# A change to a kernel

A Trainium2 kernel in raw Bass. Each change is traced through the code before it is run; then its result is given, and at the end why.

## The inputs

From the reference program:

~~~python
kernel_name = 'mk_xattn_ffn_d4_seqx_r8_3eec24'
~~~

The reference program's inputs, by name, type and shape:

~~~text
x: float32 [4, 256, 256]
ctx_2048: float32 [4, 1601, 256]
mask_BxS2_bk0: bool [4, 1601]
L0_ffn_gate_w: float32 [32, 256]
L0_ffn_w_gate_proj: float32 [32, 96, 256]
L0_ffn_w_up_proj: float32 [32, 96, 256]
L0_ffn_w_down_proj: float32 [32, 256, 96]
L1_xattn_decay: float32 []
L1_xattn_W_in: float32 [256, 256]
L1_xattn_b_in: float32 [256]
L1_xattn_W_out: float32 [256, 256]
L1_xattn_b_out: float32 [256]
L1_xattn_gamma: float32 [256]
L1_xattn_beta: float32 [256]
L1_ffn_gate_w: float32 [8, 256]
L1_ffn_router_bias: float32 [8]
L1_ffn_W1: float32 [8, 256, 176]
L1_ffn_W3: float32 [8, 256, 176]
L1_ffn_W2: float32 [8, 176, 256]
L1_ffn_sw1: float32 [352, 256]
L1_ffn_sw3: float32 [352, 256]
L1_ffn_sw2: float32 [256, 352]
L2_xattn_wq: float32 [256, 2048]
L2_xattn_wk: float32 [256, 512]
L2_xattn_wv: float32 [256, 512]
L2_xattn_wo: float32 [2048, 256]
L2_xattn_wk_ctx: float32 [256, 512]
L2_xattn_wv_ctx: float32 [256, 512]
L2_xattn_q_norm_w: float32 [128]
L2_xattn_k_norm_w: float32 [128]
L2_ffn_Wr: float32 [256, 4]
L2_ffn_br: float32 [4]
L2_ffn_Wg: float32 [4, 256, 1024]
L2_ffn_Wu: float32 [4, 256, 1024]
L2_ffn_Wd: float32 [4, 1024, 256]
L3_xattn_Wq: float32 [256, 256]
L3_xattn_Wk: float32 [256, 256]
L3_xattn_Wv: float32 [256, 256]
L3_ffn_w_gate: float32 [1024, 256]
L3_ffn_w_up: float32 [1024, 256]
L3_ffn_w_down: float32 [256, 1024]
~~~

## The kernel

This version passes the check below. Parts that the changes do not touch are left out, as marked.

~~~python
from contextlib import ExitStack
import numpy as np
import concourse.bass as bass
from concourse import mybir
F32 = mybir.dt.float32
F32R = mybir.dt.float32r
BF16 = mybir.dt.bfloat16
F16 = mybir.dt.float16
U8 = mybir.dt.uint8
ACT = mybir.ActivationFunctionType
ALU = mybir.AluOpType
AX = mybir.AxisListType
P = 128
B, S, D = 4, 256, 256
DC = D // P
TB = S // P
NT = B * TB
NTOK = B * S
M = 1601
MC = -(-M // P)
ML = M - (MC - 1) * P
BANK = 512
# ... lines 23 to 25 left out
BIG = 1e30
LOWEST = -3.0e38
MOE = {"L0": (32, 96, 0), "L1": (8, 176, 352), "L2": (4, 1024, 0)}
QH, KH, HD = 16, 4, 128
REP = QH // KH
# ... lines 31 to 43 left out
    def then(self, engine, instruction):
        instruction.then_inc(self.sem, 1)
        self.done += 1
        value = self.base + self.done
        engine.wait_ge(self.sem, value if self.i is None else self.i * self.per + value)
# ... lines 49 to 53 left out
def program(nc, t, out):
    with ExitStack() as stack:
# ... lines 56 to 59 left out
        def sb(name, shape, dt=F32, scope=stack):
            return scope.enter_context(nc.sbuf_tensor(name, shape, dt))
        psum = stack.enter_context(nc.psum_tensor("psum", [P, 8 * BANK], F32))
        def bank(n, width=BANK, at=0):
            return psum[:, n * BANK + at:n * BANK + at + width]
# ... lines 65 to 67 left out
        ident = sb("ident", [P, P])
        identb = sb("identb", [P, P], BF16)
        identh = sb("identh", [P, P], F16)
        half_power = sb("half_power", [P, 2 * HD])
        zerob = sb("zerob", [1, BANK], BF16)
# ... lines 73 to 80 left out
        decay_total = sb("decay_total", [P, 1])
        r_earlier = sb("r_earlier", [P, 8, 8])
# ... lines 83 to 89 stand in the diff
        x_upd = sem("x_upd")
        ln_stats, ln_mv, ln_veps, ln_rstd = sem("ln_stats"), sem("ln_mv"), sem("ln_veps"), sem("ln_rstd")
        xn_done = sem("xn_done")
        xT_ps = sem("xT_ps")
        xT_cp = sem("xT_cp")
        xT_lo = sem("xT_lo")
# ... lines 96 to 102 stand in the diff
        def norm_plan(transposed, split):
            at = dict(norm_count, transposed=transposed, split=split)
# ... lines 105 to 135 left out
        def norm_tensor(pe, at):
            for n in range(NT):
                pe.wait_ge(xn_done, NT * at["k"] + n + 1)
                for c in range(DC):
                    last_t = pe.transpose(bank(2 * c + n // 4, P, (n % 4) * P),
                                          xn[:, n, c * P:(c + 1) * P], ident[:, :])
                if n % 4 == 3:
                    last_t.then_inc(xT_ps, 1)
        def norm_scalar(act, at):
            dst = xhi if at["split"] else xT
            for q in range(4):
                hf, c = q // 2, q % 2
                act.wait_ge(xT_ps, at["ps"] + hf + 1)
                act.activation(dst[:, c, hf * HALF:(hf + 1) * HALF], bank(2 * c + hf),
                               ACT.Copy).then_inc(xT_cp, 1)
# ... lines 151 to 195 left out
        def l0x_scalar(act):
# ... lines 197 to 200 left out
            with act.Fori(0, B // 2) as i:
                for s in range(2):
                    n = i * 2 + s
                    act.activation(l0_xb[s][:, :, :], xT[:, :, bass.ds(n * S, S)], ACT.Copy)\
# ... lines 205 to 209 left out
                    for k in range(TB):
                        for q in range(TG):
                            act.wait_ge(l0_T, (i * 4 + 2 * s + k) * TG + q + 1)
                            if q < TG - 1:
                                ins = act.activation(l0_pt[k][:, 4 * q:4 * q + 4, :], bank(4 + q % 2), ACT.Copy)
                            else:
                                ins = act.activation(l0_pt[k][0:ML, MC - 1, :], bank(4 + q % 2, P)[0:ML, :], ACT.Copy)
                            ins.then_inc(l0_ptd, 1)
        def l0x_vector(v):
            v.wait_ge(decay_sig, 1)
            v.wait_ge(consts, NCONST)
# ... lines 221 to 223 left out
            with v.Fori(0, B // 2) as i:
                dve_steps.enter(i, 2 * (5 + 2 * TB))
                for s in range(2):
                    n = i * 2 + s
                    v.wait_ge(c_land[s], 64 * (i + 1))
                    dve_steps.then(v, v.tensor_scalar(c_bias[s][:, :], c_mask[s][:, :], 16 * BIG, -16 * BIG,
                                                      ALU.mult, ALU.add))
                    dve_steps.then(v, v.tensor_reduce(l0_top[:, :], c_bias[s][:, :], AX.X, ALU.max))
                    dve_steps.then(v, v.tensor_scalar(c_any[s][:, :], l0_top[:, :], -1.0, None, ALU.is_ge))
# ... lines 233 to 255 left out
        def l0x_tensor(pe):
            with pe.Fori(0, B // 2) as i:
                for s in range(2):
                    pe.wait_ge(c_land[s], 64 * (i + 1))
                    pe.wait_ge(l0_xbd, i * 2 + s + 1)
                    for k in range(TB):
                        pe.wait_ge(l0_masked, i * 4 + 2 * s + k)
                        for a in range(0, M, BANK):
                            z = min(a + BANK, M)
# ... lines 265 to 268 left out
                    for k in range(TB):
                        tile = i * 4 + 2 * s + k
                        pe.wait_ge(l0_exp, tile + 1)
                        for q in range(TG):
                            if q >= 2:
                                pe.wait_ge(l0_ptd, tile * TG + q - 1)
                            for j in range(4 * q, min(4 * q + 4, MC)):
                                r = chunk_rows(j)
                                mm = pe.transpose(bank(4 + q % 2, P, (j % 4) * P)[0:r, :],
                                                  l0_p[k][:, j * P:j * P + r], ident[:, :])
# ... lines 279 to 286 left out
        def constants_pool(g):
            for tile in (ident, identb, identh):
                pool_steps.then(g, g.memset(tile[:, :], 0.0))
                g.affine_select(out=tile[:, :], in_=tile[:, :], compare_op=ALU.not_equal, fill=1.0,
                                base=0, pattern=[[-1, P]], channel_multiplier=1).then_inc(consts, 1)
# ... lines 292 to 299 stand in the diff
                            base=0, pattern=[[0, REP], [1, P]], channel_multiplier=-1).then_inc(consts, 1)
            pool_steps.then(g, g.memset(r_earlier[:, :, :], 1.0))
            g.affine_select(out=r_earlier[:, :, :], in_=r_earlier[:, :, :], compare_op=ALU.is_gt, fill=0.0,
# ... lines 303 to 349 left out
        def three(pe, dst, lhs, rhs, start, stop):
            pe.matmul(dst, lhs[0], rhs[0], start=start, stop=False)
            pe.matmul(dst, lhs[0], rhs[1], start=False, stop=False)
            return pe.matmul(dst, lhs[1], rhs[0], start=False, stop=stop)
        moe_plan = {}
        def moe_prepare(name, index, layer):
            experts, hidden, shared = MOE[name]
            plan = {"ln": norm_plan(True, True), "index": index, "n": moe_chunks(name), "experts": experts,
                    "slots": experts + (shared > 0), "x_at": X_AT[layer],
                    "pairs": sum(moe_chunks(m) for m in list(MOE)[:index])}
# ... lines 360 to 376 left out
        def moe_pool(g, name):
            p = moe_plan[name]
            pairs = p["n"] // 2
            for hf in range(2):
                m0 = p["pairs"] + hf * pairs
                with g.Fori(0, pairs) as i:
                    pool_steps.enter(i, 4)
                    for s in range(2):
# ... lines 385 to 387 left out
                        pool_steps.then(g, g.tensor_tensor(w_hi_gu[s][:, :], gu, ones[:, 0:1].to_broadcast([P, 2 * D]), ALU.mult))
# ... lines 389 to 392 left out
                        pool_steps.then(g, g.tensor_tensor(w_hi_d[s][:, :], d, ones[:, 0:1].to_broadcast([P, D]), ALU.mult))
                        g.tensor_tensor(w_lo_d[s][:, :], d, w_hi_d[s][:, :].bitcast(F32), ALU.subtract)\
                            .then_inc(w_d[s], 1)
                pool_steps.leave(pairs)
        def moe_scalar(act, name):
            p = moe_plan[name]
            norm_scalar(act, p["ln"])
            k, E = p["index"], p["experts"]
            for hf in range(2):
                act.wait_ge(r_logT, 2 * k + hf + 1)
                act.activation(r_logsT[0:E, hf * HALF:(hf + 1) * HALF], bank(6 + hf)[0:E, :], ACT.Copy).then_inc(r_logTd, 1)
# ... lines 404 to 412 left out
            for hf in range(2):
# ... lines 414 to 419 left out
                for c in range(DC):
                    act.activation(e_out[:, c, :], bank(c), ACT.Copy).then_inc(e_outd, 1)
# ... lines 422 to 432 left out
        def moe_vector(v, name):
            p = moe_plan[name]
            k, E, n_slots = p["index"], p["experts"], p["slots"]
# ... lines 436 to 446 left out
            if name == "L0":
# ... lines 448 to 451 left out
                for n in range(NT):
                    ins = v.match_replace(b[:, n, :], r_top[:, n, :], log[:, n, :], -BIG)
# ... lines 454 to 515 left out
        def moe_tensor(pe, name):
            p = moe_plan[name]
            k, E, n3 = p["index"], p["experts"], 3 * p["slots"]
            norm_tensor(pe, p["ln"])
            def gate_up(s, pair, cols):
                pe.wait_ge(w_gu[s], pair + 1)
                pe.wait_ge(e_hd[s], pair)
                for at, dst in ((0, G_BANK), (D, U_BANK)):
                    for c in range(DC):
                        w = slice(at + c * P, at + (c + 1) * P)
                        three(pe, bank(dst[s]), (w_hi_gu[s][:, w], w_lo_gu[s][:, w]),
# ... lines 527 to 540 left out
            for hf in range(2):
                tok = slice(hf * HALF, (hf + 1) * HALF)
                for c in range(DC):
                    mm = three(pe, bank(6 + hf)[0:E, :], (r_whi[:, c, 0:E], r_wlo[:, c, 0:E]),
# ... lines 545 to 547 left out
            for n in range(NT):
                mm = pe.transpose(bank(5, E, n * E), r_logsT[0:E, n * P:(n + 1) * P], ident[0:E, 0:E])
# ... lines 550 to 552 left out
            for n in range(NT):
                mm = pe.transpose(bank(7).bitcast(BF16)[0:n3, n * P:(n + 1) * P],
                                  r_parts[:, n, 0:n3], identb[:, :])
# ... lines 556 to 559 left out
            for hf in range(2):
# ... lines 561 to 586 left out
                for n in range(NT // 2):
                    for c in range(DC):
                        if n == 0:
                            pe.wait_ge(e_outd, 4 * k + 2 * hf + c + 1)
                        mm = pe.transpose(bank((3, 5)[n // 2], P, (n % 2) * D + c * P),
                                          e_out[:, c, n * P:(n + 1) * P], ident[:, :])
# ... lines 593 to 637 left out
        def l1x_tensor(pe):
# ... lines 639 to 652 left out
            for b in range(B):
                for c in range(DC):
                    mm = pe.matmul(bank(2 + b // 2, P, (b % 2) * D + c * P), l1_wide[:, c, b, :], ident[:, :],
# ... lines 656 to 660 left out
        KC = MC + TB
        KG = -(-KC // 4)
        MX = M + S
        U = REP * TB
        QW = REP * P
        TURNS = B * KH
        l2_ctx = sb("l2_ctx", [P, DC, M], F32, l2)
        l2_w = sb("l2_w", [P, DC, 4 * HD + REP * HD], F32, l2)
        l2_wo = sb("l2_wo", [P, QH, D], F32, l2)
        l2_xb = sb("l2_xb", [P, DC, S], F32, l2)
        l2_kraw = [sb(f"l2_kraw{n}", [P, 4, HD], F32, l2) for n in range(2)]
        l2_kn = [sb(f"l2_kn{n}", [P, 4, HD], F32, l2) for n in range(2)]
        l2_ra = sb("l2_ra", [P, TB, HD], F32, l2)
        l2_rb = sb("l2_rb", [P, TB, HD], F32, l2)
        l2_q = sb("l2_q", [P, TB, REP, HD], F32, l2)
        l2_qa = sb("l2_qa", [P, TB, REP, HD], F32, l2)
        l2_qb = sb("l2_qb", [P, TB, REP, HD], F32, l2)
        l2_vhi = [sb(f"l2_vhi{s}", [P, KC, HD], F32R, l2) for s in range(2)]
        l2_vlo = [sb(f"l2_vlo{s}", [P, KC, HD], F32R, l2) for s in range(2)]
        l2_kThi = [sb(f"l2_kThi{s}", [P, MX + 1], F32R, l2) for s in range(2)]
        l2_kTlo = [sb(f"l2_kTlo{s}", [P, MX + 1], F32R, l2) for s in range(2)]
# ... lines 682 to 685 left out
        l2_phi = [sb(f"l2_phi{n}", [P, QW], F32R, l2) for n in range(3)]
        l2_plo = [sb(f"l2_plo{n}", [P, QW], F32R, l2) for n in range(3)]
        l2_rec = [sb(f"l2_rec{k}", [P, REP], F32, l2) for k in range(TB)]
# ... lines 689 to 695 left out
        l2_kms, l2_krs = sb("l2_kms", [P, KG, 4], F32, l2), sb("l2_krs", [P, KG, 4], F32, l2)
        l2_qms, l2_qrs = sb("l2_qms", [P, U], F32, l2), sb("l2_qrs", [P, U], F32, l2)
        l2_qsq, l2_ksq = sb("l2_qsq", [P, U], F32, l2), sb("l2_ksq", [P, KG, 4], F32, l2)
        l2_mx4, l2_mx = sb("l2_mx4", [P, U, KG], F32, l2), sb("l2_mx", [P, U], F32, l2)
        l2_ones = sb("l2_ones", [P, P], F32R, l2)
        l2.close()
        (l2_cland, l2_wland, l2_pland, l2_proj, l2_qc, l2_kvc, l2_vl, l2_ksqd, l2_kmsd, l2_krsd, l2_qmsd, l2_qrsd,
         l2_knd, l2_kxd, l2_qnd, l2_kT, l2_kTh, l2_kTl, l2_qT, l2_qTh, l2_qTl, l2_near, l2_far, l2_top, l2_mT, l2_md, l2_s, l2_e,
         l2_lo, l2_accd, l2_pv, l2_sum, l2_inv, l2_o, l2_y) = (sem(n) for n in (
             "l2_cland l2_wland l2_pland l2_proj l2_qc l2_kvc l2_vl l2_ksqd l2_kmsd l2_krsd l2_qmsd l2_qrsd "
             "l2_knd l2_kxd l2_qnd l2_kT l2_kTh l2_kTl l2_qT l2_qTh l2_qTl l2_near l2_far l2_top l2_mT l2_md l2_s l2_e "
             "l2_lo l2_accd l2_pv l2_sum l2_inv l2_o l2_y").split())
        STEPS = [(k, j) for k in range(TB) for j in range(MC + k + 1)]
        NS = len(STEPS)
        TILE_END = [max(c for c in range(NS) if STEPS[c][0] == k) for k in range(TB)]
# ... lines 711 to 724 stand in the diff
        PV_AT = [TILE_END[0] + 2, 1]
        SUM_AT = [21, 1]
        Y_AT = [(26, 28), (3, 5)]
        def max_pieces(c):
            return [(k, h, q) for k, q, first, n in SEARCH_AT.get(c, []) for h in range(first, first + n)]
# ... lines 730 to 735 stand in the diff
                SHARED.append(("project", c))
            SHARED += [("search", SEARCH.index(piece)) for piece in max_pieces(c)]
        def shared_bank(slot, kind, i):
# ... lines 739 to 745 stand in the diff
            if not (isinstance(count, int) and count <= 0):
                engine.wait_ge(semaphore, count)
        def ahead(c, by, g, n):
            return (g, c + by) if c + by < NS else (n, c + by - NS)
# ... lines 750 to 777 left out
        def l2x_pool(g_):
            def sums(g, c):
# ... lines 780 to 783 left out
                if j == 1:
                    need(g_, l2_sum, g * TB + (k - 1))
                g_.wait_ge(l2_e, g * (2 * NS) + 2 * (c + 1))
                first = l2_p[(c - 1) % 3] if j == 1 else l2_acc[k]
                if j > 1:
                    g_.wait_ge(l2_accd, g * NS + c)
                g_.tensor_tensor(l2_acc[k][0:r, :], first[0:r, :], l2_p[c % 3][0:r, :], ALU.add)\
                    .then_inc(l2_accd, 2 if j == 1 else 1)
            def turn(g, slot, n):
                for c in range(NS):
# ... lines 794 to 796 left out
                    if n is None:
                        continue
# ... lines 799 to 811 stand in the diff
        def l2x_scalar(act):
            norm_scalar(act, ln_l2x)
            act.preload_act_table(ACT.Exp)
            act.wait_ge(l2_pland, 16 * 6)
            def exp(g, c):
                k, j = STEPS[c]
                r = key_cols(j)[1]
                act.wait_ge(l2_s, g * NS + (c + 1))
                last = c - 3 if c >= 3 else NS - 2 + c if c < 2 else NS - 3
                done = (g * NS + last if c >= 3 else g * NS + (last - NS)) + 1
                need(act, l2_pv, done)
                need(act, l2_accd, done)
                src = bank(c % 3)[0:r, :]
                act.activation(l2_phi[c % 3][0:r, :], src, ACT.Exp).then_inc(l2_e, 1)
                act.activation(l2_p[c % 3][0:r, :], src, ACT.Exp).then_inc(l2_e, 1)
            def products(g, k):
                act.wait_ge(l2_pv, g * NS + (TILE_END[k] + 1))
                need(act, l2_y, (g * TB + k - TB + 1) * 2)
                act.activation(l2_oT[k][:, :], bank(3 + k), ACT.Copy).then_inc(l2_o, 1)
            def turn(g, slot, n):
                new = 1 - slot
                for c in range(NS):
                    if n is not None and c < TB:
                        act.wait_ge(l2_proj, n * NPROJ + (c + 1))
                        need(act, l2_qT, n * TB)
                        need(act, l2_qnd, n)
                        src = bank(shared_bank(new, "project", c))
                        act.activation(l2_q[:, c, :, :], src, ACT.Copy).then_inc(l2_qc, 1)
                        for h in range(REP):
# ... lines 841 to 853 stand in the diff
                        exp(at, step)
                    if g is not None and c == PV_AT[0]:
                        products(g, 0)
                    if g is not None and c == PV_AT[1] and not (isinstance(g, int) and g == 0):
# ... lines 858 to 874 stand in the diff
                                ins = act.activation(l2_kThi[new][:, M:MX], bank(7, S, M - a), ACT.Copy)
                            ins.then_inc(l2_kTh, 1)
                    for k in range(TB):
                        if c == QT_AT[k]:
                            act.wait_ge(l2_qT, n * TB + (k + 1))
                            act.activation(l2_qThi[new][:, k, :], bank(7), ACT.Copy).then_inc(l2_qTh, 1)
            l2_turns(act, turn)
# ... lines 882 to 890 stand in the diff
            for (own, other), w in ((rope_q, l2_qw), (rope_k, l2_kw)):
                for k in range(TB):
# ... lines 893 to 898 left out
            own, other = (r[:, :, :].unsqueeze(2).to_broadcast([P, TB, REP, HD]) for r in rope_q)
            def rest(g, c):
                k, j = STEPS[c]
                r = key_cols(j)[1]
                v.wait_ge(l2_e, g * (2 * NS) + 2 * (c + 1))
                v.tensor_tensor(l2_plo[c % 3][0:r, :], l2_p[c % 3][0:r, :], l2_phi[c % 3][0:r, :].bitcast(F32), ALU.subtract)\
                    .then_inc(l2_lo, 1)
            def inverse(g, k):
                v.wait_ge(l2_sum, g * TB + (k + 1))
                v.reciprocal(l2_rec[k][:, :], bank(7, REP)).then_inc(l2_inv, 1)
            def add_out(g, k, half):
# ... lines 910 to 913 left out
                for i in range(REP // 2):
                    h = half * (REP // 2) + i
                    ins = v.scalar_tensor_tensor(row, bank(7, D, i * D), l2_rec[k][:, h:h + 1], row, ALU.mult, ALU.add)
                    if i == 0:
# ... lines 918 to 924 stand in the diff
                v.wait_ge(l2_mT, g * TB + (k + 1))
                v.scalar_tensor_tensor(l2_m[slot][0:REP, k, :].rearrange("h (a n) -> h a n", a=REP),
                                       bank(7, P)[0:REP, :].unsqueeze(1).to_broadcast([REP, REP, P]), -1.0,
                                       ident[0:REP, 0:REP].unsqueeze(2).to_broadcast([REP, REP, P]), ALU.mult, ALU.mult)\
# ... lines 929 to 937 stand in the diff
                    i = SEARCH.index((k, h, q))
                    a, z = piece_cols(k, q)
                    v.wait_ge(l2_near, n * NM + (i + 1))
                    u = k * REP + h
                    v.tensor_reduce(l2_mx4[:, u, q:q + 1], bank(shared_bank(slot, "search", i), z - a), AX.X, ALU.max)\
                        .then_inc(l2_far, 1)
# ... lines 944 to 958 left out
                for k in range(TB):
                    if c == QT_AT[k]:
# ... lines 961 to 985 stand in the diff
                        if q == KG - 1:
                            ins = v.tensor_tensor(l2_kTlo[slot][:, M:MX], bank(7, S, M - a), l2_kThi[slot][:, M:MX].bitcast(F32),
                                                  ALU.subtract)
                        ins.then_inc(l2_kTl, 1)
            def turn(g, slot, n):
                for c in range(NS):
# ... lines 992 to 994 left out
                    if n is not None:
                        prepare(c, 1 - slot, n)
                        if c == TOP_AT:
                            tops(n, 0)
                        if c == M_AT:
                            shifts(n, 1 - slot, 0)
                    if g is not None:
                        if c == 0:
                            tops(g, 1)
                        if c == M1_AT:
                            shifts(g, slot, 1)
# ... lines 1006 to 1017 left out
        def l2x_tensor(pe):
            norm_tensor(pe, ln_l2x)
            def scores(g, slot, c):
                k, j = STEPS[c]
                a, r = key_cols(j)
                even = r + r % 2
# ... lines 1024 to 1030 stand in the diff
                keys = slice(a, a + even)
                if j == MC + k:
                    pe.matmul(dst, identb[:, :], causal_T[:, :, :].rearrange("p h n -> p (h n)"), start=True, stop=False)
                pe.matmul(dst, l2_ones[:, 0:even], l2_m[slot][:, k, :], start=(j < MC + k), stop=False)
                three(pe, dst, (l2_kThi[slot][:, keys], l2_kTlo[slot][:, keys]),
                      (l2_qThi[slot][:, k, :], l2_qTlo[slot][:, k, :]), False, True).then_inc(l2_s, 1)
# ... lines 1037 to 1049 stand in the diff
                    pe.wait_ge(x_upd, g * (2 * TB) + (X_AT[4] + 2))
                for h in range(REP):
                    mm = pe.matmul(bank(7, 1, h), l2_acc[k][:, h * P:(h + 1) * P], ones[:, 0:1], start=True, stop=True)
                mm.then_inc(l2_sum, 1)
            def output(g, k, half):
# ... lines 1055 to 1059 left out
                for i in range(REP // 2):
                    h = half * (REP // 2) + i
                    mm = pe.matmul(bank(7, D, i * D), l2_oT[k][:, h * P:(h + 1) * P],
                                   l2_wo[:, bass.ds((g % KH) * REP + h, 1), :].rearrange("p o d -> p (o d)"),
                                   start=True, stop=True)
                mm.then_inc(l2_y, 1)
            def maxima(g, k):
                pe.wait_ge(l2_top, g * TB + (k + 1))
                pe.transpose(bank(7, P)[0:REP, :], l2_mx[:, k * REP:(k + 1) * REP], ident[:, :]).then_inc(l2_mT, 1)
            def bank_free(kind, i, n):
                at = SHARED.index((kind, i)) - 2
                if at < 0:
                    need(pe, l2_far, n * NM)
                elif SHARED[at][0] == "search":
                    pe.wait_ge(l2_far, n * NM + (SHARED[at][1] + 1))
                elif SHARED[at][1] < TB:
                    pe.wait_ge(l2_qc, n * (NQC * TB) + NQC * (SHARED[at][1] + 1))
                else:
                    pe.wait_ge(l2_vl, n * KC + (SHARED[at][1] - TB + 1))
# ... lines 1079 to 1090 stand in the diff
                if c == 0:
                    pe.wait_ge(l2_wland, n * 16 + 16)
                    pe.wait_ge(l2_cland, (n // KH) * 32 + 32)
# ... lines 1094 to 1100 stand in the diff
                        elif j < MC:
                            lhs, cols = l2_ctx[:, d, j * P:j * P + chunk_rows(j)], slice(0, 2 * HD)
                            into = dst[0:chunk_rows(j), 0:2 * HD]
# ... lines 1104 to 1107 left out
            def prepare(c, slot, n):
                for k in range(TB):
                    if c == QT_AT[k]:
                        pe.wait_ge(l2_qnd, n + 1)
                        if k == 0:
                            need(pe, l2_md, n * TB)
                        else:
                            pe.wait_ge(l2_qTl, n * TB + k)
# ... lines 1116 to 1133 stand in the diff
                    pieces = max_pieces(c) if n is not None else []
                    if n is not None:
# ... lines 1136 to 1149 stand in the diff
                        if c == SUM_AT[1] and later:
                            sums(g - 1, 1)
# ... lines 1152 to 1158 left out
                        if c == SUM_AT[0]:
                            if n is not None:
                                pe.wait_ge(l2_kTl, (n + 1) * KG)
                            sums(g, 0)
                    if c == M_AT and n is not None:
                        if g is not None:
                            pe.wait_ge(l2_inv, g * TB + 1)
                        else:
                            pe.wait_ge(l2_kTl, (n + 1) * KG)
# ... lines 1168 to 1174 left out
                    if n is not None:
                        prepare(c, 1 - slot, n)
# ... lines 1177 to 1255 left out
        def l3x_pool(g):
            g.wait_ge(x_upd, X_AT[6])
            def stage(b, n, parity, before):
                need(g, l3_vsd, n + b * NG)
# ... lines 1260 to 1283 left out
        def l3x_scalar(act):
            norm_scalar(act, ln_l3x)
            act.preload_act_table(ACT.Exp)
            def pair(b, i, new, last):
                if b is None:
                    return
                for c in range(C3):
                    act.wait_ge(l3_s, i * C3 + (b * (NP * C3) + c + 1))
                    act.activation(l3_p[ring[c]][:, :], psum[:, (c % 2) * 2 * BANK:(c % 2 + 1) * 2 * BANK], ACT.Exp,
# ... lines 1293 to 1370 left out
        def l3x_tensor(pe):
            pe.wait_ge(l3_wland, 32)
            def project(new, i, m, context, last):
# ... lines 1374 to 1379 left out
                need(pe, l3_kvd, k * 2)
# ... lines 1381 to 1385 left out
            def turn(b, new, i, m):
# ... lines 1387 to 1390 left out
                else:
                    need(pe, l3_Td, k)
# ... lines 1393 to 1407 left out
            def values(b, i, c):
                a, j = c // MC, c % MC
                if j == 0:
                    pe.wait_ge(l3_vsd, i * 2 + (b * NG + a + 1))
                pe.wait_ge(l3_e, i * C3 + (b * (NP * C3) + c + 1))
                for h in range(HG):
                    mm = pe.matmul(bank(4 + a, S)[h * 32:(h + 1) * 32, :], l3_vs[a][:, j, h, :],
                                   l3_p[ring[c]][:, h * S:(h + 1) * S], start=(j == 0), stop=(j == MC - 1))
                mm.then_inc(l3_pv, 1)
            def out(b, i, a, new, last):
# ... lines 1418 to 1424 left out
                for k in range(TB):
                    mm = pe.transpose(bank(7, P, k * P), l3_o[a][:, k * P:(k + 1) * P], ident[:, :])
                mm.then_inc(l3_oT, 1)
            def pair(b, i, new, last):
                proj_at, pair_at, turn_at = EARLY if b is None else BESIDE
                for c in range(C3):
# ... lines 1431 to 1436 left out
                    if b is not None:
                        values(b, i, c)
# ... lines 1439 to 1476 left out
        def l3f_sync(sp):
            sp.wait_ge(x_upd, X_AT[7])
            for n, name in enumerate(("L3_gate", "L3_up", "L3_down")):
# ... lines 1480 to 1487 left out
        def l3f_vector(v):
# ... lines 1489 to 1521 left out
            with v.Fori(0, B) as b:
# ... lines 1523 to 1527 left out
                for k in range(TB):
                    v.wait_ge(f3_scd, (b + 1) * TB)
                    v.wait_ge(f3_gd, b * TB + (k + 1))
                    v.scalar_tensor_tensor(f3_h[k][:, :], psum[:, 2 * BANK:4 * BANK], f3_sut[:, k:k + 1], f3_g[k][:, :],
# ... lines 1532 to 1544 left out
        def l3f_scalar(act):
            act.preload_act_table(ACT.Silu)
            with act.Fori(0, B) as b:
                for k in range(TB):
                    act.wait_ge(f3_scd, (b + 1) * TB)
                    act.wait_ge(f3_gu, b * TB + (k + 1))
                    act.activation(f3_g[k][:, :], psum[:, 0:2 * BANK], ACT.Silu, scale=f3_sgt[:, k:k + 1]).then_inc(f3_gd, 1)
                for k in range(TB):
                    act.wait_ge(f3_hq, b * TB + (k + 1))
                    act.activation(f3_hb[k][:, :], f3_h[k][:, :], ACT.Copy, bias=-MAGIC).then_inc(f3_hbd, 1)
                    act.wait_ge(f3_hTp, b * TB + (k + 1))
                    act.activation(f3_hT[k][:, :, :].rearrange("p c n -> p (c n)"), bank(4 + k).bitcast(BF16), ACT.Copy)\
                        .then_inc(f3_hTd, 1)
        def l3f_tensor(pe):
# ... lines 1559 to 1562 left out
            for n in range(NT):
                for c in range(DC):
                    mm = pe.transpose(bank(2 * c + n // 4).bitcast(BF16)[:, n % 4 * P:(n % 4 + 1) * P],
                                      f3_xb[:, n, c * P:(c + 1) * P], identb[:, :])
# ... lines 1567 to 1645 left out
        def _(pe):
            pe.wait_ge(consts, NCONST)
# ... lines 1648 to 1682 left out
    data = {
        "x": a["x"],
        "ctx": ctx,
        "ctx_T": ctx.reshape(B, M, DC, P).transpose(0, 3, 2, 1),
        "mask": a["mask_BxS2_bk0"],
        "L0_w": expert_chunks("L0", a["L0_ffn_w_gate_proj"].reshape(e0 * h0, D),
# ... lines 1689 to 1749 left out
~~~

## The check

Each version is built for the chip and then run in the instruction-level simulator with its race detector on. The run must end, and the outputs must be finite and agree with the reference within bounds. A version can fail by a data race, a semaphore race, a deadlock, NaN or inf, wrong values, a read of memory that it has not written, or a refusal by the build. The simulator fills memory that was never written with NaN and refuses most reads of bytes that still belong to an earlier tile. The race detector takes semaphore waits and drains, with what follows from them, as order. Queue order serves between TensorE's matmuls and transposes, except in the row-tile case below; on another engine it does not order a compute instruction's write after an earlier compute instruction's read, whatever the distance. It also counts as data races, when nothing orders them, two engines on one PSUM bank and 32-partition quadrant, reads included; two matmuls from different row tiles of one tiling mode into one bank and quadrant; and two Pool instructions in which different Q7 cores both read or both write the same 16 partitions, the cores being counted from each operand's start partition. A wait on an engine's compute instruction covers its earlier compute instructions. Most reads of SBUF or PSUM bytes last written under another tensor's name are refused, padding included.

## Change 1, to the kernel above

~~~diff
--- before.py
+++ after.py
@@ -83,7 +83,7 @@
         l1_in, l1_out = sb("l1_in", [P, DC, D]), sb("l1_out", [P, DC, D])
         l1_bin, l1_bout = sb("l1_bin", [P, DC]), sb("l1_bout", [P, DC])
         l1_gamma, l1_beta = sb("l1_gamma", [P, D]), sb("l1_beta", [P, D])
-        causal = sb("causal", [P, BANK], BF16)
+        causal = sb("causal", [P, BANK + 1], BF16)
         causal_T = sb("causal_T", [P, REP, P], BF16)
         x_land = sem("x_land")
         consts = sem("consts")
@@ -96,7 +96,7 @@
         dve_steps = Steps(sem("dve_steps"))
         pool_steps = Steps(sem("pool_steps"))
         out_done = sem("out_done")
-        NCONST = 7
+        NCONST = 8
         UPDATES = [NT, NT, NT, NT, 2 * B * KH * TB, NT, B * NG, NT]
         X_AT = [sum(UPDATES[:k]) for k in range(len(UPDATES) + 1)]
         norm_count = {"k": 0, "ps": 0, "cp": 0, "lo": 0}
@@ -292,8 +292,9 @@
             pool_steps.then(g, g.memset(half_power[:, :], -0.5))
             g.memset(ones[:, :], 1.0).then_inc(consts, 1)
             g.memset(zerob[:, :], 0.0).then_inc(consts, 1)
-            pool_steps.then(g, g.memset(causal[:, :], 0.0))
-            g.affine_select(out=causal[:, BANK - P:], in_=causal[:, BANK - P:], compare_op=ALU.is_ge, fill=-BIG,
+            pool_steps.then(g, g.memset(causal[:, 0:BANK], 0.0))
+            g.memset(causal[:, BANK:BANK + 1], -BIG).then_inc(consts, 1)
+            g.affine_select(out=causal[:, BANK - P:BANK], in_=causal[:, BANK - P:BANK], compare_op=ALU.is_ge, fill=-BIG,
                             base=0, pattern=[[-1, P]], channel_multiplier=1).then_inc(consts, 1)
             pool_steps.then(g, g.memset(causal_T[:, :, :], 0.0))
             g.affine_select(out=causal_T[:, :, :], in_=causal_T[:, :, :], compare_op=ALU.is_ge, fill=-BIG,
@@ -711,14 +712,18 @@
         NPROJ = TB + KC
         NQC = 1 + REP
         Q_AT, KV_AT = 0, TB
-        QT_AT = [8, 10]
-        KSQ_AT = [6, 10, 14, 17]
-        KN_AT = [8, 12, 16, 19]
-        KT_AT = [12, 14, 18, 20]
-        SEARCH_AT = {13: [(0, 0, 0, 2)], 14: [(0, 0, 2, 2)], 15: [(0, 1, 0, 2)], 16: [(0, 1, 2, 2)], 17: [(1, 0, 0, 2)],
-                     18: [(1, 0, 2, 2)], 19: [(0, 2, 0, 2)], 20: [(0, 2, 2, 2)], 21: [(0, 3, 0, 2)], 22: [(0, 3, 2, 2)],
-                     23: [(1, 1, 0, 2)], 24: [(1, 1, 2, 2)], 25: [(1, 2, 0, 2)], 26: [(1, 2, 2, 2)], 27: [(1, 3, 0, 2)],
-                     28: [(1, 3, 2, 2)]}
+        GROUPS = [3, 0, 1, 2]
+        CHUNKS = [j for q in GROUPS for j in range(4 * q, min(4 * q + 4, KC))]
+        CHUNK_AT = [CHUNKS.index(j) for j in range(KC)]
+        GROUP_END = [max(CHUNK_AT[4 * q:4 * q + 4]) + 1 for q in range(KG)]
+        QT_AT = [8, 9]
+        KSQ_AT = {3: 5, 0: 9, 1: 13, 2: 17}
+        KN_AT = {3: 8}
+        KT_AT = {3: 10, 0: 12, 1: 16, 2: 19}
+        SEARCH_AT = {11: [(0, 3, 0, 1)], 12: [(0, 3, 1, 1)], 13: [(0, 3, 2, 2)], 14: [(0, 0, 0, 1)], 15: [(0, 0, 1, 1)],
+                     16: [(0, 0, 2, 2)], 17: [(0, 1, 0, 2)], 18: [(0, 1, 2, 2)], 19: [(1, 3, 0, 2)], 20: [(0, 2, 0, 2)],
+                     21: [(0, 2, 2, 2)], 22: [(1, 3, 2, 2)], 23: [(1, 0, 0, 2)], 24: [(1, 0, 2, 2)], 25: [(1, 1, 0, 2)],
+                     26: [(1, 1, 2, 2)], 27: [(1, 2, 0, 2)], 28: [(1, 2, 2, 2)]}
         TOP_AT = 22
         M_AT = 24
         M1_AT = 6
@@ -730,6 +735,9 @@
         SEARCH = [piece for c in range(NS) for piece in max_pieces(c)]
         NM = len(SEARCH)
         assert NM == U * KG
+        SEARCHED = [max(i for i in range(NM) if SEARCH[i][0] == k) + 1 for k in range(TB)]
+        def group_place(j):
+            return GROUPS.index(j // 4)
         SHARED = []
         for c in range(NS):
             if c < NPROJ:
@@ -739,7 +747,7 @@
             return 5 + (slot * len(SHARED) + SHARED.index((kind, i))) % 2
         def piece_cols(k, q):
             a, z = q * BANK, min(q * BANK + BANK, M + (k + 1) * P)
-            return a - (z - a) % 2, z
+            return a, z + (z - a) % 2
         def key_cols(j):
             return (j * P, chunk_rows(j)) if j < MC else (M + (j - MC) * P, P)
         def need(engine, semaphore, count):
@@ -799,13 +807,13 @@
                     if c == 2:
                         g_.wait_ge(l2_qmsd, n + 1)
                         g_.tensor_tensor(l2_qrs[:, :], l2_qms[:, :], half_power[:, 0:U], ALU.pow).then_inc(l2_qrsd, 1)
-                    for q in range(KG):
+                    for place, q in enumerate(GROUPS):
                         if c == KSQ_AT[q]:
                             nb = min(4, KC - 4 * q)
-                            g_.wait_ge(l2_kmsd, n * KG + (q + 1))
+                            g_.wait_ge(l2_kmsd, n * KG + (place + 1))
                             g_.tensor_tensor(l2_krs[:, q, 0:nb], l2_kms[:, q, 0:nb], half_power[:, 0:nb], ALU.pow).then_inc(l2_krsd, 1)
-                            g_.wait_ge(l2_krsd, n * KG + (q + 1))
-                            g_.tensor_tensor(l2_kn[q % 2][:, 0:nb, :], l2_kraw[q % 2][:, 0:nb, :],
+                            g_.wait_ge(l2_krsd, n * KG + (place + 1))
+                            g_.tensor_tensor(l2_kn[place % 2][:, 0:nb, :], l2_kraw[place % 2][:, 0:nb, :],
                                              l2_krs[:, q, 0:nb].unsqueeze(2).to_broadcast([P, nb, HD]), ALU.mult)\
                                 .then_inc(l2_knd, 1)
             l2_turns(g_, turn)
@@ -841,13 +849,14 @@
                             act.activation(l2_qa[:, c, h, :], src[:, h * HD:(h + 1) * HD], ACT.Square,
                                            accum_out=l2_qsq[:, c * REP + h:c * REP + h + 1]).then_inc(l2_qc, 1)
                     elif n is not None and c < NPROJ:
-                        j = c - TB
+                        j = CHUNKS[c - TB]
+                        place = group_place(j)
                         r = key_cols(j)[1]
                         act.wait_ge(l2_proj, n * NPROJ + (c + 1))
                         if j % 4 == 0:
-                            need(act, l2_knd, n * KG + (j // 4 - 1))
+                            need(act, l2_knd, n * KG + (place - 1))
                         kv = bank(shared_bank(new, "project", c), 2 * HD)
-                        act.activation(l2_kraw[j // 4 % 2][0:r, j % 4, :], kv[0:r, 0:HD], ACT.Copy).then_inc(l2_kvc, 1)
+                        act.activation(l2_kraw[place % 2][0:r, j % 4, :], kv[0:r, 0:HD], ACT.Copy).then_inc(l2_kvc, 1)
                         act.activation(l2_vhi[new][0:r, j, :], kv[0:r, HD:2 * HD], ACT.Copy).then_inc(l2_kvc, 1)
                     at, step = ahead(c, 2, g, n)
                     if at is not None:
@@ -858,17 +867,17 @@
                         products(g - 1, 1)
                     if n is None:
                         continue
-                    for q in range(KG):
+                    for place, q in enumerate(GROUPS):
                         nb = min(4, KC - 4 * q)
                         if c == KSQ_AT[q]:
-                            act.wait_ge(l2_kvc, n * (2 * KC) + 2 * min(KC, 4 * q + 4))
-                            need(act, l2_kT, n * KG + (q - 1))
+                            act.wait_ge(l2_kvc, n * (2 * KC) + 2 * GROUP_END[q])
+                            need(act, l2_kT, n * KG + (place - 1))
                             for j in range(nb):
-                                act.activation(l2_kn[q % 2][:, j, :], l2_kraw[q % 2][:, j, :], ACT.Square,
+                                act.activation(l2_kn[place % 2][:, j, :], l2_kraw[place % 2][:, j, :], ACT.Square,
                                                accum_out=l2_ksq[:, q, j:j + 1]).then_inc(l2_ksqd, 1)
-                    for q in range(KG):
+                    for place, q in enumerate(GROUPS):
                         if c == KT_AT[q]:
-                            act.wait_ge(l2_kT, n * KG + (q + 1))
+                            act.wait_ge(l2_kT, n * KG + (place + 1))
                             a, z = q * BANK, min(q * BANK + BANK, M)
                             ins = act.activation(l2_kThi[new][:, a:z], bank(7, z - a), ACT.Copy, scale=l2_kwc[:, 0:1])
                             if q == KG - 1:
@@ -882,9 +891,10 @@
             products(TURNS - 1, 1)
         def l2x_vector(v):
             v.wait_ge(x_upd, X_AT[4])
-            dve_steps.then(v, v.memset(l2_kraw[1][:, :, :], 0.0))
+            dve_steps.then(v, v.memset(l2_kraw[0][:, :, :], 0.0))
             v.tensor_copy(l2_ones[:, :], ones[:, :])
             for s in range(2):
+                v.memset(l2_kThi[s][:, MX:MX + 1].bitcast(F32), 0.0)
                 dve_steps.then(v, v.memset(l2_m[s][:, :, :].bitcast(F32), 0.0))
             v.wait_ge(l2_pland, 16 * 6)
             hh = HD // 2
@@ -918,7 +928,7 @@
                         dve_steps.then(v, ins)
                 ins.then_inc(x_upd, 1)
             def tops(g, k):
-                v.wait_ge(l2_far, g * NM + (SEARCH.index((k, REP - 1, KG - 1)) + 1))
+                v.wait_ge(l2_far, g * NM + SEARCHED[k])
                 v.tensor_reduce(l2_mx[:, k * REP:(k + 1) * REP], l2_mx4[:, k * REP:(k + 1) * REP, :], AX.X, ALU.max)\
                     .then_inc(l2_top, 1)
             def shifts(g, slot, k):
@@ -929,9 +939,9 @@
                     .then_inc(l2_md, 1)
             def prepare(c, slot, n):
                 if TB <= c < NPROJ:
-                    j = c - TB
+                    j = CHUNKS[c - TB]
                     r = key_cols(j)[1]
-                    v.wait_ge(l2_kvc, n * (2 * KC) + 2 * (j + 1))
+                    v.wait_ge(l2_kvc, n * (2 * KC) + 2 * (CHUNK_AT[j] + 1))
                     v.tensor_tensor(l2_vlo[slot][0:r, j, :], bank(shared_bank(slot, "project", c), 2 * HD)[0:r, HD:2 * HD],
                                     l2_vhi[slot][0:r, j, :].bitcast(F32), ALU.subtract).then_inc(l2_vl, 1)
                 for k, h, q in max_pieces(c):
@@ -961,25 +971,24 @@
                         v.wait_ge(l2_qTh, n * TB + (k + 1))
                         v.tensor_tensor(l2_qTlo[slot][:, k, :], bank(7), l2_qThi[slot][:, k, :].bitcast(F32), ALU.subtract)\
                             .then_inc(l2_qTl, 1)
-                for q in range(KG):
+                for q in GROUPS:
                     nb = min(4, KC - 4 * q)
-                    kn = l2_kn[q % 2]
                     if c == KSQ_AT[q]:
-                        v.wait_ge(l2_ksqd, n * KC + min(KC, 4 * q + 4))
+                        v.wait_ge(l2_ksqd, n * KC + GROUP_END[q])
                         v.tensor_scalar(l2_kms[:, q, 0:nb], l2_ksq[:, q, 0:nb], 1.0 / HD, RMS_EPS, ALU.mult, ALU.add)\
                             .then_inc(l2_kmsd, 1)
-                for q in range(KG):
+                for place, q in enumerate(GROUPS):
                     nb = min(4, KC - 4 * q)
-                    kn = l2_kn[q % 2]
-                    if c == KN_AT[q] and q == KG - 1:
-                        v.wait_ge(l2_knd, (n + 1) * KG)
+                    kn = l2_kn[place % 2]
+                    if q == KG - 1 and c == KN_AT[q]:
+                        v.wait_ge(l2_knd, n * KG + (place + 1))
                         kx = kn[:, nb - TB:nb, :]
                         v.tensor_tensor(l2_ra[:, :, :], kx, rope_k[0][:, :, :], ALU.mult)
                         v.tensor_tensor(l2_rb[:, :, 0:hh], kx[:, :, hh:HD], rope_k[1][:, :, 0:hh], ALU.mult)
                         dve_steps.then(v, v.tensor_tensor(l2_rb[:, :, hh:HD], kx[:, :, 0:hh], rope_k[1][:, :, hh:HD], ALU.mult))
                         v.tensor_tensor(kx, l2_ra[:, :, :], l2_rb[:, :, :], ALU.add).then_inc(l2_kxd, 1)
                     if c == KT_AT[q]:
-                        v.wait_ge(l2_kTh, n * KG + (q + 1))
+                        v.wait_ge(l2_kTh, n * KG + (place + 1))
                         a, z = q * BANK, min(q * BANK + BANK, M)
                         ins = v.scalar_tensor_tensor(l2_kTlo[slot][:, a:z], bank(7, z - a), l2_kwc[:, 0:1],
                                                      l2_kThi[slot][:, a:z].bitcast(F32), ALU.mult, ALU.subtract)
@@ -1024,7 +1033,7 @@
                 if j == 0:
                     pe.wait_ge(l2_md, g * TB + (k + 1))
                 if k == 0:
-                    pe.wait_ge(l2_kTl, g * KG + (j // 4 + 1))
+                    pe.wait_ge(l2_kTl, g * KG + (group_place(j) + 1))
                 last = c - 3 if c >= 3 else NS - 2 + c if c < 2 else NS - 3
                 need(pe, l2_e, (g * (2 * NS) + 2 * (last + 1)) if c >= 3 else g * (2 * NS) + 2 * (last - NS + 1))
                 dst = bank(c % 3)[0:even, :]
@@ -1037,13 +1046,16 @@
             def values(g, slot, c):
                 k, j = STEPS[c]
                 r = key_cols(j)[1]
-                pe.wait_ge(l2_lo, g * NS + (c + 1))
+                pe.wait_ge(l2_e, g * (2 * NS) + (2 * c + 1))
                 if j == 0:
                     need(pe, l2_o, g * TB + (k - 1))
                 if k == 0:
-                    pe.wait_ge(l2_vl, g * KC + (j + 1))
-                three(pe, bank(3 + k), (l2_vhi[slot][0:r, j, :], l2_vlo[slot][0:r, j, :]),
-                      (l2_phi[c % 3][0:r, :], l2_plo[c % 3][0:r, :]), j == 0, j == MC + k).then_inc(l2_pv, 1)
+                    pe.wait_ge(l2_vl, g * KC + (CHUNK_AT[j] + 1))
+                vhi, vlo, phi = l2_vhi[slot][0:r, j, :], l2_vlo[slot][0:r, j, :], l2_phi[c % 3][0:r, :]
+                pe.matmul(bank(3 + k), vhi, phi, start=(j == 0), stop=False)
+                pe.matmul(bank(3 + k), vlo, phi, start=False, stop=False)
+                pe.wait_ge(l2_lo, g * NS + (c + 1))
+                pe.matmul(bank(3 + k), vhi, l2_plo[c % 3][0:r, :], start=False, stop=(j == MC + k)).then_inc(l2_pv, 1)
             def sums(g, k):
                 pe.wait_ge(l2_accd, g * NS + (TILE_END[k] + 1))
                 if k == 1:
@@ -1079,12 +1091,12 @@
             def search(slot, n, k, h, q):
                 i = SEARCH.index((k, h, q))
                 a, z = piece_cols(k, q)
-                pe.wait_ge(l2_kTh, n * KG + (q + 1))
+                pe.wait_ge(l2_kTh, n * KG + (GROUPS.index(q) + 1))
                 bank_free("search", i, n)
                 at = shared_bank(slot, "search", i)
                 masked = q == KG - 1
                 if masked:
-                    pe.matmul(bank(at, z - a), identb[:, :], causal[:, BANK - (z - a):], start=True, stop=False)
+                    pe.matmul(bank(at, z - a), identb[:, :], causal[:, BANK + 1 - (z - a):], start=True, stop=False)
                 pe.matmul(bank(at, z - a), l2_qThi[slot][:, k, h * P:(h + 1) * P], l2_kThi[slot][:, a:z],
                           start=not masked, stop=True).then_inc(l2_near, 1)
             def project(c, slot, n):
@@ -1094,7 +1106,7 @@
                 if c < NPROJ:
                     bank_free("project", c, n)
                     dst = bank(shared_bank(slot, "project", c))
-                    j = c - TB
+                    j = CHUNKS[c - TB]
                     for d in range(DC):
                         if c < TB:
                             lhs, cols, into = l2_xb[:, d, c * P:(c + 1) * P], slice(4 * HD, None), dst
@@ -1116,18 +1128,18 @@
                         for h in range(REP):
                             mm = pe.transpose(bank(7, P, h * P), l2_q[:, k, h, :], ident[:, :])
                         mm.then_inc(l2_qT, 1)
-                for q in range(KG):
+                for place, q in enumerate(GROUPS):
                     if c == KT_AT[q]:
-                        pe.wait_ge(l2_knd, n * KG + (q + 1))
+                        pe.wait_ge(l2_knd, n * KG + (place + 1))
                         if q == KG - 1:
                             pe.wait_ge(l2_kxd, n + 1)
-                        if q == 0:
+                        if place == 0:
                             pe.wait_ge(l2_qTl, (n + 1) * TB)
                         else:
-                            pe.wait_ge(l2_kTl, n * KG + q)
+                            pe.wait_ge(l2_kTl, n * KG + place)
                         for j in range(4 * q, min(4 * q + 4, KC)):
                             a, r = key_cols(j)
-                            mm = pe.transpose(bank(7, r, a - q * BANK), l2_kn[q % 2][0:r, j % 4, :], ident[0:r, 0:r])
+                            mm = pe.transpose(bank(7, r, a - q * BANK), l2_kn[place % 2][0:r, j % 4, :], ident[0:r, 0:r])
                         mm.then_inc(l2_kT, 1)
             def turn(g, slot, n):
                 for c in range(NS):
@@ -1136,14 +1148,12 @@
                         project(c, 1 - slot, n)
                     for piece in pieces[0:1]:
                         search(1 - slot, n, *piece)
-                    if g is not None:
-                        values(g, slot, c)
-                    for piece in pieces[2:3]:
-                        search(1 - slot, n, *pieces[1])
                     at, step = ahead(c, 3, g, n)
                     if at is not None:
                         scores(at, slot if c + 3 < NS else 1 - slot, step)
-                    for piece in pieces[-1:] if len(pieces) > 1 else []:
+                    if g is not None:
+                        values(g, slot, c)
+                    for piece in pieces[1:]:
                         search(1 - slot, n, *piece)
                     if g is not None:
                         later = not isinstance(g, int) or g >= 1
~~~

### Trace

1. The diff, in order.
- `causal` grows to 513 bf16 columns, and `NCONST` goes from 7 to 8.
- Pool fills column 512 with `-BIG` and increments `consts`; the `affine_select` is cut to columns 384:512.
- New tables `GROUPS`, `CHUNKS`, `CHUNK_AT`, `GROUP_END`; new `QT_AT`, `KSQ_AT`, `KN_AT`, `KT_AT`, `SEARCH_AT`; also `SEARCHED` and `group_place`.
- `piece_cols` pads on the right.
- Pool, ScalarE, VectorE and TensorE index `l2_kraw`, `l2_kn` and the counts by place.
- VectorE clears `l2_kraw[0]` and column MX of both `l2_kThi`.
- `tops` waits for `SEARCHED[k]`.
- `values` waits for `l2_e`, then for `l2_lo` before its third matmul.
- `search` shifts its causal slice.
- The PE turn issues `scores` before `values`.

2. Constants. MC=13, KC=15, KG=4, MX=1857, NS=14+15=29, NPROJ=17. CHUNKS = 12,13,14,0..11. `CHUNK_AT` gives 12→0, 14→2, 0→3, 11→14. `GROUP_END` = [7,11,15,3]. Group 3 is projected at c=2..4, group 0 at 5..8, group 1 at 9..12, group 2 at 13..16. `KSQ_AT` is 5, 9, 13, 17, each after its group.

3. `consts`. The printed increments are three identities, ones, zerob, causal and causal_T, 7 in all, plus the new one: 8. Can a wait be met early? The printed waits use NCONST, the total, and all increments are Pool's. Column 512 is disjoint from 384:512, and each memset starts at partition 0, so each Q7 core keeps its own partitions. The memset of 0:512 is followed by its step wait. Closed.

4. Padding in `search`. For k=0, q=3: a=1536, z=1729, width 193 becomes 194, z=1730. The mask slice starts at 513-194=319; own keys begin at position 65, mask column 384, the diagonal's start; position 193 meets column 512, `-BIG`. For k=1: z=1858, width 322, slice from 191; position 65 is column 256 (zeros), position 193 is 384, position 321 is 512. Groups 0 to 2 have width 512 and no pad. Column 1729 is a real key written by the `M:MX` copy, and masked. The bf16 slice starting at an odd element is element-aligned, which the Trainium skill's SBUF page accepts.

5. Who writes `l2_kThi` column 1857? ScalarE writes only up to MX. The new `v.memset(l2_kThi[s][:, MX:MX + 1].bitcast(F32), 0.0)` writes it, under its own name. Is it ordered before the PE's read? The first search follows KT place 0, which waits for `l2_qTl`, a later VectorE increment. It stands after `v.wait_ge(x_upd, X_AT[4])`, beside the existing overlay memsets. The column survives because no printed line overwrites it while layer 2 runs.

6. `l2_kraw` and `l2_kn`. Chunk 12 fills 65 rows of `l2_kraw[0][:,0,:]`; the tail rows come from the moved memset, later from group 1, finite either way. The fourth slot is not read, since nb=3. Reuse of kraw: place p waits for `l2_knd` n*4+p-1, which is place p-2 finished; place 0 gets 4n-1, place 2 of the previous turn. Reuse of kn: `l2_kT` n*4+p-1 likewise. At n=0 the non-positive counts are skipped. `l2_ksqd` climbs to 3, 7, 11, 15, equal to `GROUP_END` in issue order.

7. Rotary on own keys. VectorE at c=8 waits for `l2_knd` 4n+1, Pool's work at c=5. `kx` is slots 1:3, chunks 13 and 14, in `l2_kn[0]`. Does the next write of `l2_ra` race with the last add's read? That add raises `l2_kxd`, PE waits for it, and `l2_kT`, `l2_kTh` lead back to VectorE. Ordered.

8. Bank 7. Uses are QT at 8 and 9, KT at 10, 12, 16, 19, sums at 21. QT 1 waits for `l2_qTl` 2n+1; KT place 0 waits for 2(n+1); places 1 to 3 wait for `l2_kTl` 4n+place; sums wait for all four. Group 3 lands at columns 0, 65 and 193, as ScalarE and VectorE read it. PE at 12 needs `l2_kTl` 1 from VectorE at 10, and place 1's `l2_knd` from Pool at 9. No cycle.

9. Searches. Counts: 1+1+2+1+1+2 up to c=16, then 24, total 32; each (k,q) gets all four heads. (0,3) starts at 11 after KT at 10, (0,0) at 14 after 12, (0,1) at 17 after 16, (0,2) at 20 after 19. Last piece for k=0 is index 17, so `SEARCHED[0]`=18, reached at c=21 before `TOP_AT`=22; `SEARCHED[1]`=32. Could a k=0 piece be missed? No: indices 12 and 13 are (1,3), the other sixteen are k=0.

10. Banks 5 and 6. SHARED has 49 entries in PE issue order. Index 12 is the first search; its bank is held by projection 10, so it waits for `l2_vl` 15n+9, which VectorE raises at c=10 after `l2_kvc` covers both ScalarE copies. Index 17, second search of c=13, waits for projection 13, `l2_vl` 12. Indices 0 and 1 wait for all earlier searches. The CHUNK_AT count for `l2_kvc` matches ScalarE's order.

11. `scores` before `values`. At c=10, scores of step 13 writes bank 1 and waits for both exps of step 10; that exp needed `l2_pv` for step 7 only. At the wrap, c=26 scores next step 0 in bank 0 and needs exp 27, issued at ScalarE's c=25, needing values 24. At c=27, scores next step 1 needs exp 28, which needs values 25. ScalarE's exp of next step 0 waits for values 27, which PE issues without needing it. At c=28, scores next step 2 needs exp 26. No cycle, and each score bank's last reader is waited for.

12. `values`. `l2_e` at 2c+1 is the phi increment of step c; ScalarE is strict FIFO, per the Trainium skill's PSUM page, and one wait covers earlier instructions. So phi is ready for two matmuls; plo is read only after `l2_lo` c+1. The `l2_o` and `l2_vl` waits precede `start=True`. `l2_pv` is still attached to the last matmul, so phi and plo reuse stays protected, and `l2_p` reuse through `l2_lo` and `l2_accd` as well.

13. Reordered `l2_vl` and `l2_kTl` reads. Scores j=12 or 13 wait for place count 1, j=0 for 2, j=8 for 4; even width 66 for chunk 12 reads column 1601, also in group 3. Values use `CHUNK_AT[j]+1`. Vhi of the new slot is overwritten only after `l2_proj`, which follows the old readers on PE.

14. Left out: the loading code that refills `l2_ctx` and `l2_xb`. The last context chunk now comes at c=16, not 14, and the printed lines do not show on which `l2_proj` count the refill waits. The verdict does not rest on it.

15. No fault emerges from the printed lines. The riskiest new access is the read of column 1857 of `l2_kThi`, closed by the new VectorE memset and PE's `l2_qTl` wait. The early phi read is closed by `l2_e` 2c+1. The forecast is a pass, with the unseen refill as the main residue.

Verdict before the run: it passes the check (chance of passing: 84 in 100).

### Result

The version passed the check. It also gave the right result on a Trainium2 chip.

## Why change 1 passed

A near version read memory that it had not written, or went out of bounds:

~~~text
RuntimeError: Attempt to read data for sbuf tensor l2_kThi0 (id: 120) accessed memory that's potentially conflicting with
  - l0_pt0 (line 61, 
~~~

From that version to this one:

~~~diff
--- before.py
+++ after.py
@@ -84,5 +84,5 @@
         l1_bin, l1_bout = sb("l1_bin", [P, DC]), sb("l1_bout", [P, DC])
         l1_gamma, l1_beta = sb("l1_gamma", [P, D]), sb("l1_beta", [P, D])
-        causal = sb("causal", [P, BANK], BF16)
+        causal = sb("causal", [P, BANK + 1], BF16)
         causal_T = sb("causal_T", [P, REP, P], BF16)
         x_land = sem("x_land")
@@ -97,5 +97,5 @@
         pool_steps = Steps(sem("pool_steps"))
         out_done = sem("out_done")
-        NCONST = 7
+        NCONST = 8
         UPDATES = [NT, NT, NT, NT, 2 * B * KH * TB, NT, B * NG, NT]
         X_AT = [sum(UPDATES[:k]) for k in range(len(UPDATES) + 1)]
@@ -293,6 +293,7 @@
             g.memset(ones[:, :], 1.0).then_inc(consts, 1)
             g.memset(zerob[:, :], 0.0).then_inc(consts, 1)
-            pool_steps.then(g, g.memset(causal[:, :], 0.0))
-            g.affine_select(out=causal[:, BANK - P:], in_=causal[:, BANK - P:], compare_op=ALU.is_ge, fill=-BIG,
+            pool_steps.then(g, g.memset(causal[:, 0:BANK], 0.0))
+            g.memset(causal[:, BANK:BANK + 1], -BIG).then_inc(consts, 1)
+            g.affine_select(out=causal[:, BANK - P:BANK], in_=causal[:, BANK - P:BANK], compare_op=ALU.is_ge, fill=-BIG,
                             base=0, pattern=[[-1, P]], channel_multiplier=1).then_inc(consts, 1)
             pool_steps.then(g, g.memset(causal_T[:, :, :], 0.0))
@@ -747,5 +748,5 @@
         def piece_cols(k, q):
             a, z = q * BANK, min(q * BANK + BANK, M + (k + 1) * P)
-            return a - (z - a) % 2, z
+            return a, z + (z - a) % 2
         def key_cols(j):
             return (j * P, chunk_rows(j)) if j < MC else (M + (j - MC) * P, P)
@@ -894,4 +895,5 @@
             v.tensor_copy(l2_ones[:, :], ones[:, :])
             for s in range(2):
+                v.memset(l2_kThi[s][:, MX:MX + 1].bitcast(F32), 0.0)
                 dve_steps.then(v, v.memset(l2_m[s][:, :, :].bitcast(F32), 0.0))
             v.wait_ge(l2_pland, 16 * 6)
@@ -1095,5 +1097,5 @@
                 masked = q == KG - 1
                 if masked:
-                    pe.matmul(bank(at, z - a), identb[:, :], causal[:, BANK - (z - a):], start=True, stop=False)
+                    pe.matmul(bank(at, z - a), identb[:, :], causal[:, BANK + 1 - (z - a):], start=True, stop=False)
                 pe.matmul(bank(at, z - a), l2_qThi[slot][:, k, h * P:(h + 1) * P], l2_kThi[slot][:, a:z],
                           start=not masked, stop=True).then_inc(l2_near, 1)
~~~

The fragile place is the even-width padding in `search` once group 3 comes first. For q=3 the widths are 193 (k=0) and 321 (k=1), both odd. The near version pads left with `return a - (z - a) % 2, z`, so a=1535. Column 1535 belongs to group 2, whose `l2_kThi` copy is placed at c=19, while (0, 3) is searched from c=11 behind `l2_kTh` place count 1. On the first fill of `l2_kThi0` that column still holds another tensor's bytes. This matches the message's `l2_kThi0` conflicting with `l0_pt0`; it names no column, so 1535 is likely. In the old order group 3 was searched last for each k (k=0 from c=21), after group 2 had been written at c=18.

This version uses `return a, z + (z - a) % 2`. For k=0 the pad is column 1729, written with group 3's `M:MX` copy. For k=1 it is 1857, which `v.memset(l2_kThi[s][:, MX:MX + 1].bitcast(F32), 0.0)` writes; VectorE's later `l2_qTl`, awaited by TensorE, covers it. `causal[:, BANK + 1 - (z - a):]` puts the new `-BIG` column on the pad, so it cannot win the maximum. The deciding rule is the check's: most reads of bytes last written under another name are refused, padding included.

The trace in hindsight. The forecast was right. Steps 4 and 5 decided it: right padding lands on 1729 or 1857, each written and masked. They never asked what left padding would touch, so the hazard at column 1535 under the new group order went unnamed. Step 8 is incomplete: "Uses are QT at 8 and 9, KT at 10, 12, 16, 19, sums at 21" omits the printed bank 7 uses by maxima (`M1_AT` 6, `M_AT` 24), outputs (`Y_AT` 26, 28, 3, 5) and the second sum (`SUM_AT[1]` 1). The other counts recompute: 32 searches, `SEARCHED[0]` 18, 49 shared entries, mask starts 319 and 191. Step 14 rested on left-out loading lines; the pass finds no refill fault in this version under the check.

To carry over. When groups of a buffer are produced in a new order, recompute every padded slice that crosses a group edge, and check that the extra column is already written under that name and is masked.
